# Rebalancing the depthwise 3x3 taps of the q/k phase among the tensor, scalar and vector engines, with a separate split for each channel tile

A Trainium2 kernel in raw Bass, reviewed for correctness before it was run.

## The reference

~~~python
import numpy as np
import jax
import jax.numpy as jnp
def _softmax(x, axis=-1):
    return jax.nn.softmax(x, axis=axis)
def _gelu(x):
    return jax.nn.gelu(x, approximate=True)
def _silu(x):
    return jax.nn.silu(x)
def _sigmoid(x):
    return jax.nn.sigmoid(x)
def _layernorm(x, axis=-1, eps=1e-5):
    m = jnp.mean(x, axis=axis, keepdims=True)
    v = jnp.var(x, axis=axis, keepdims=True)
    return (x - m) / jnp.sqrt(v + eps)
def _scatter_add(tgt, idx, src, axis=0):
    return tgt.at[idx].add(src)
def _segment_sum(src, seg, n):
    return jax.ops.segment_sum(src, seg, n)
kernel_name = 'mk_conv_preact_d2_conv_nhwc192_b1c6e3'
def setup_inputs(seed: int = 0):
    np.random.seed(seed)
    _w = jnp.asarray
    def _rec_inputs():
        import jax
        import jax.numpy as jnp
        _gk = jax.random.key(seed)
        x = -0.0002221 + 1 * jax.random.normal(jax.random.fold_in(_gk, 1), (2, 256, 256, 192), jnp.float32)
        return x
    x = _rec_inputs()
    def _L0_conv_setup():
        import jax, jax.numpy as jnp
        import numpy as np
        DN = ('NHWC', 'HWIO', 'NHWC')
        def _mdta(x, w_qkv, b_qkv, w_dw, b_dw, temperature, w_out, b_out):
            B, H, W, C = x.shape
            heads = temperature.shape[1]
            c = C // heads
            qkv = jax.lax.conv_general_dilated(x, w_qkv, (1, 1), 'SAME', dimension_numbers=DN) + b_qkv
            qkv = jax.lax.conv_general_dilated(qkv, w_dw, (1, 1), 'SAME', dimension_numbers=DN, feature_group_count=3 * C) + b_dw
            q, k, v = jnp.split(qkv, 3, axis=-1)
            def to_heads(t):
                return t.reshape(B, H * W, heads, c).transpose(0, 2, 3, 1)
            q, k, v = (to_heads(q), to_heads(k), to_heads(v))
            q = q / jnp.maximum(jnp.linalg.norm(q, axis=-1, keepdims=True), 1e-12)
            k = k / jnp.maximum(jnp.linalg.norm(k, axis=-1, keepdims=True), 1e-12)
            attn = jnp.einsum('bhcn,bhdn->bhcd', q, k) * temperature
            attn = jax.nn.softmax(attn, axis=-1)
            out = jnp.einsum('bhcd,bhdn->bhcn', attn, v)
            out = out.transpose(0, 3, 1, 2).reshape(B, H, W, C)
            out = jax.lax.conv_general_dilated(out, w_out, (1, 1), 'SAME', dimension_numbers=DN) + b_out
            return out
        key = jax.random.key(seed)
        ks = jax.random.split(key, 5)
        B, H, W, C = (2, 256, 256, 192)
        heads = 4
        x = jax.random.normal(ks[0], (B, H, W, C), dtype=jnp.float32)
        w_qkv = jax.random.normal(ks[1], (1, 1, C, 3 * C), dtype=jnp.float32) * 0.05
        b_qkv = jnp.zeros((3 * C,), dtype=jnp.float32)
        w_dw = jax.random.normal(ks[2], (3, 3, 1, 3 * C), dtype=jnp.float32) * 0.05
        b_dw = jnp.zeros((3 * C,), dtype=jnp.float32)
        temperature = jnp.ones((1, heads, 1, 1), dtype=jnp.float32)
        w_out = jax.random.normal(ks[3], (1, 1, C, C), dtype=jnp.float32) * 0.05
        b_out = jnp.zeros((C,), dtype=jnp.float32)
        return {'x': x, 'w_qkv': w_qkv, 'b_qkv': b_qkv, 'w_dw': w_dw, 'b_dw': b_dw, 'temperature': temperature, 'w_out': w_out, 'b_out': b_out}
    _L0_conv_all = _L0_conv_setup()
    _L0_conv_in = {k: v for k, v in _L0_conv_all.items() if k in ('w_qkv', 'b_qkv', 'w_dw', 'b_dw', 'temperature', 'w_out', 'b_out', )}
    del _L0_conv_all
    def _L1_conv_setup():
        import jax, jax.numpy as jnp
        import numpy as np
        from jax import lax
        DIM = 192
        def s6_scan(x, A, Bv, Cv, Dv, res_scale):
            N, L, C = x.shape
            h0 = jnp.zeros((N, C), dtype=x.dtype)
            dr = Dv + res_scale
            def step(h, xt):
                h = jnp.matmul(h, A) + Bv * xt
                y = Cv * h + dr * xt
                return (h, y)
            _, ys = lax.scan(step, h0, jnp.swapaxes(x, 0, 1))
            return jnp.swapaxes(ys, 0, 1)
        key = jax.random.key(seed)
        k1, k2, k3, k4, k5 = jax.random.split(key, 5)
        B, H, W, C = (8, 128, 128, DIM)
        x = jax.random.normal(k1, (B, H, W, C), dtype=jnp.float32)
        A = 0.05 * jax.random.normal(k2, (C, C), dtype=jnp.float32)
        Bv = jax.random.normal(k3, (C,), dtype=jnp.float32)
        Cv = jax.random.normal(k4, (C,), dtype=jnp.float32)
        Dv = jax.random.normal(k5, (C,), dtype=jnp.float32)
        res_scale = jnp.ones((1,), dtype=jnp.float32)
        return {'x': x, 'A': A, 'Bv': Bv, 'Cv': Cv, 'Dv': Dv, 'res_scale': res_scale}
    _L1_conv_all = _L1_conv_setup()
    _L1_conv_in = {k: v for k, v in _L1_conv_all.items() if k in ('A', 'Bv', 'Cv', 'Dv', 'res_scale', )}
    del _L1_conv_all
    return {
        "x": x,
        "L0_conv_w_qkv": _L0_conv_in["w_qkv"],
        "L0_conv_b_qkv": _L0_conv_in["b_qkv"],
        "L0_conv_w_dw": _L0_conv_in["w_dw"],
        "L0_conv_b_dw": _L0_conv_in["b_dw"],
        "L0_conv_temperature": _L0_conv_in["temperature"],
        "L0_conv_w_out": _L0_conv_in["w_out"],
        "L0_conv_b_out": _L0_conv_in["b_out"],
        "L1_conv_A": _L1_conv_in["A"],
        "L1_conv_Bv": _L1_conv_in["Bv"],
        "L1_conv_Cv": _L1_conv_in["Cv"],
        "L1_conv_Dv": _L1_conv_in["Dv"],
        "L1_conv_res_scale": _L1_conv_in["res_scale"],
    }
def reference(x, L0_conv_w_qkv, L0_conv_b_qkv, L0_conv_w_dw, L0_conv_b_dw, L0_conv_temperature, L0_conv_w_out, L0_conv_b_out, L1_conv_A, L1_conv_Bv, L1_conv_Cv, L1_conv_Dv, L1_conv_res_scale):
    import jax
    import jax.numpy as jnp
    def _L0_conv_ref(x, w_qkv, b_qkv, w_dw, b_dw, temperature, w_out, b_out):
        import jax, jax.numpy as jnp
        import numpy as np
        DN = ('NHWC', 'HWIO', 'NHWC')
        def _mdta(x, w_qkv, b_qkv, w_dw, b_dw, temperature, w_out, b_out):
            B, H, W, C = x.shape
            heads = temperature.shape[1]
            c = C // heads
            qkv = jax.lax.conv_general_dilated(x, w_qkv, (1, 1), 'SAME', dimension_numbers=DN) + b_qkv
            qkv = jax.lax.conv_general_dilated(qkv, w_dw, (1, 1), 'SAME', dimension_numbers=DN, feature_group_count=3 * C) + b_dw
            q, k, v = jnp.split(qkv, 3, axis=-1)
            def to_heads(t):
                return t.reshape(B, H * W, heads, c).transpose(0, 2, 3, 1)
            q, k, v = (to_heads(q), to_heads(k), to_heads(v))
            q = q / jnp.maximum(jnp.linalg.norm(q, axis=-1, keepdims=True), 1e-12)
            k = k / jnp.maximum(jnp.linalg.norm(k, axis=-1, keepdims=True), 1e-12)
            attn = jnp.einsum('bhcn,bhdn->bhcd', q, k) * temperature
            attn = jax.nn.softmax(attn, axis=-1)
            out = jnp.einsum('bhcd,bhdn->bhcn', attn, v)
            out = out.transpose(0, 3, 1, 2).reshape(B, H, W, C)
            out = jax.lax.conv_general_dilated(out, w_out, (1, 1), 'SAME', dimension_numbers=DN) + b_out
            return out
        return _mdta(x, w_qkv, b_qkv, w_dw, b_dw, temperature, w_out, b_out)
    def _L1_conv_ref(x, A, Bv, Cv, Dv, res_scale):
        import jax, jax.numpy as jnp
        import numpy as np
        from jax import lax
        DIM = 192
        def s6_scan(x, A, Bv, Cv, Dv, res_scale):
            N, L, C = x.shape
            h0 = jnp.zeros((N, C), dtype=x.dtype)
            dr = Dv + res_scale
            def step(h, xt):
                h = jnp.matmul(h, A) + Bv * xt
                y = Cv * h + dr * xt
                return (h, y)
            _, ys = lax.scan(step, h0, jnp.swapaxes(x, 0, 1))
            return jnp.swapaxes(ys, 0, 1)
        B, H, W, C = x.shape
        horiz = jnp.transpose(x, (0, 2, 1, 3)).reshape(B * W, H, C)
        y_h = s6_scan(horiz, A, Bv, Cv, Dv, res_scale).reshape(B, W, H, C)
        y_h = jnp.transpose(y_h, (0, 2, 1, 3))
        vert = x.reshape(B * H, W, C)
        y_v = s6_scan(vert, A, Bv, Cv, Dv, res_scale).reshape(B, H, W, C)
        dlen = min(H, W)
        idx = jnp.arange(dlen)
        diag_in = x[:, idx, idx, :]
        anti_in = x[:, idx, W - 1 - idx, :]
        diag_p = s6_scan(diag_in, A, Bv, Cv, Dv, res_scale)
        anti_p = s6_scan(anti_in, A, Bv, Cv, Dv, res_scale)
        zeros = jnp.zeros_like(x)
        diag_map = zeros.at[:, idx, idx, :].set(diag_p)
        anti_map = zeros.at[:, idx, W - 1 - idx, :].set(anti_p)
        return y_h + y_v + diag_map + anti_map
    def _gn(v, G=32, eps=1e-5):
        B_, H_, W_, C_ = v.shape
        g = v.reshape(B_, H_, W_, G, C_ // G)
        m = jnp.mean(g, axis=(1, 2, 4), keepdims=True)
        s = jnp.var(g, axis=(1, 2, 4), keepdims=True)
        return ((g - m) / jnp.sqrt(s + eps)).reshape(v.shape)
    def _ln_c(v, eps=1e-6):
        m = jnp.mean(v, axis=-1, keepdims=True)
        s = jnp.var(v, axis=-1, keepdims=True)
        return (v - m) / jnp.sqrt(s + eps)
    def _ln_t(v, eps=1e-5):
        m = jnp.mean(v, axis=-1, keepdims=True)
        s = jnp.var(v, axis=-1, keepdims=True)
        return (v - m) / jnp.sqrt(s + eps)
    def _to_tokens(v):
        B_, H_, W_, C_ = v.shape
        return v.reshape(B_, H_ * W_, C_)
    def _from_tokens(t, like):
        return t.reshape(like.shape)
    x = x + _L0_conv_ref(_gn(x), L0_conv_w_qkv, L0_conv_b_qkv, L0_conv_w_dw, L0_conv_b_dw, L0_conv_temperature, L0_conv_w_out, L0_conv_b_out)
    x = x + _L1_conv_ref(_gn(x), L1_conv_A, L1_conv_Bv, L1_conv_Cv, L1_conv_Dv, L1_conv_res_scale)
    return x
_drawn_inputs = setup_inputs
def setup_inputs(seed=0):
    import zlib
    import numpy as np
    out = dict(_drawn_inputs(seed))
    spreads = {'L0_conv_b_qkv': (0.0, 0.8),
     'L0_conv_b_dw': (0.0, 0.8),
     'L0_conv_temperature': (1.0, 0.6),
     'L0_conv_b_out': (0.0, 0.1)}
    factors = {'L0_conv_w_qkv': 5.416, 'L0_conv_w_dw': 5.417, 'L0_conv_w_out': 4.467}
    for name, (base, spread) in spreads.items():
        noise = np.random.default_rng([zlib.crc32(name.encode()), seed]).standard_normal(out[name].shape)
        drawn = base * np.exp(spread * noise) if base else spread * noise
        out[name] = jnp.asarray(drawn.astype(out[name].dtype))
    for name, factor in factors.items():
        out[name] = (out[name] * factor).astype(out[name].dtype)
    return out
~~~

## The kernel before

This version passed the check below.

Parts that the change does not touch are left out, as marked.

~~~python
import numpy as np
import concourse.bass as bass
from concourse import mybir
from contextlib import ExitStack
F32 = mybir.dt.float32
BF16 = mybir.dt.bfloat16
ALU = mybir.AluOpType
ACT = mybir.ActivationFunctionType
AX = mybir.AxisListType
C = 192
KC = 96
B = 2
R = 8
GROUP = 6
VEC_TAP, VEC_BQKV, VEC_BDW = 0, 9, 10
V_BV, V_CV, V_DV, V_BOUT, V_RES = range(5)
V_TEMP = 5
PSUM_BANK = 512
def group_norm_scale(nc, block, raw, mean_sq_ready, group_sum, tmp, scale, shift, gavg, eps, sems):
    s_avg, s_var, s_std, s_done = sems
    @block.tensor
    def _(pe):
# ... lines 23 to 25 left out
    def _(dve):
# ... lines 27 to 29 left out
        dve.wait_ge(s_done, 1)
        nc.vector.tensor_tensor(tmp[:, 4:8], tmp[:, 0:4], tmp[:, 0:4], ALU.mult).then_inc(s_done, 1)
        dve.wait_ge(s_done, 2)
        nc.vector.tensor_tensor(tmp[:, 8:12], g[:, :, 1], tmp[:, 4:8], ALU.subtract).then_inc(s_done, 1)
        dve.wait_ge(s_done, 3)
        nc.vector.tensor_scalar_add(tmp[:, 12:16], tmp[:, 8:12], eps).then_inc(s_var, 1)
        dve.wait_ge(s_std, 1)
        nc.vector.reciprocal(scale[:, :], tmp[:, 16:20]).then_inc(s_done, 1)
        dve.wait_ge(s_done, 4)
        nc.vector.scalar_tensor_tensor(shift[:, :], tmp[:, 0:4], -1.0, scale[:, :], ALU.mult, ALU.mult).then_inc(s_done, 1)
        dve.wait_ge(s_done, 5)
    @block.scalar
# ... lines 42 to 44 left out
def build(nc, x_cm, x_px, w_qkv, w_out, a_mat, vec128, vec96, vec_scan, select, gavg_d, mask_d, x1_d, part_d, out, H, W):
    NPX = R * W
    UNITS = NPX // PSUM_BANK
    UR = PSUM_BANK // W
    NCH = H // R
    PT = NPX // 128
    YW = W + 2
    HT = W // 128
# ... lines 53 to 58 left out
    def sb(ctx, name, shape, dt=F32):
        return ctx.enter_context(nc.sbuf_tensor(unique(name), shape, dt))
    def pb(ctx, name, shape):
        return ctx.enter_context(nc.psum_tensor(unique(name), shape, F32))
    live = []
    def sem(name):
        live.append(nc.alloc_semaphore(name=unique("s_" + name)))
# ... lines 66 to 75 left out
    with outer:
# ... lines 77 to 93 left out
        with ExitStack() as conv:
# ... lines 95 to 103 left out
            stats_phase(nc, sb, pb, sem, loop,
                NPX=NPX, UNITS=UNITS, NCH=NCH, x_cm=x_cm, x_in=x_in, acc=acc, y=y, sel=sel, gavg=gavg, mask=mask,
# ... lines 106 to 120 left out
            v_phase(nc, sb, pb, sem, loop,
                NPX=NPX, UNITS=UNITS, UR=UR, NCH=NCH, PT=PT, H=H, W=W, x_cm=x_cm, x_px=x_px, x1_d=x1_d, x_in=x_in,
# ... lines 123 to 125 left out
        with ExitStack() as scan:
            co = {n: sb(scan, n, [128, 3]) for n in ("u_mul", "u_add", "e_mul", "e_add", "d_mul", "d_add", "c_tmp", "c_base")}
            co["scale_shift"] = sb(scan, "scale_shift", [128, 3, 2])
            scan_coefficients(nc, sb, pb, sem,
                H=H, W=W, x1_sq=x1_sq, x1_mean=x1_mean, v96=v96, v_scan=v_scan, sel=sel, gavg=gavg, scale=scale2, shift=shift2, gn_tmp=gn_tmp,
# ... lines 131 to 135 left out
def stats_phase(nc, sb, pb, sem, loop, *, NPX, UNITS, NCH, x_cm, x_in, acc, y, sel, gavg, mask, v128, v96, v_scan,
# ... lines 137 to 140 left out
    NS = len(slots)
# ... lines 142 to 145 left out
    with ExitStack() as ctx:
# ... lines 147 to 149 left out
        with nc.Block() as block:
# ... lines 151 to 174 left out
            def _(dve):
                for b in range(B):
                    def body(i, first, last):
                        for s in range(NS):
                            dve.wait_ge(s_load[s], 32 * (b * (NCH // NS) + i + 1))
                            for k in range(2):
                                for u in range(UNITS):
                                    ins = nc.vector.bn_stats(
                                        stats[b][:, k, bass.ds((NS * i + s) * UNITS + u, 1), :].rearrange("p a c -> p (a c)"),
                                        slots[s][k][:, u * 512:(u + 1) * 512])
                            ins.then_inc(s_used, 1)
# ... lines 186 to 190 left out
                dve.wait_ge(s_dve, 4)
                nc.vector.tensor_tensor(moments[:, :, 0], mv[:, :, 0], mv[:, :, 0], ALU.mult).then_inc(s_dve, 1)
                dve.wait_ge(s_dve, 5)
                nc.vector.tensor_tensor(moments[:, :, 1], mv[:, :, 1], moments[:, :, 0], ALU.add).then_inc(s_dve, 1)
                dve.wait_ge(s_dve, 6)
                nc.vector.tensor_copy(moments[:, :, 0], mv[:, :, 0]).then_inc(s_mom, 1)
        with nc.Block() as block:
            group_norm_scale(nc, block, moments, (s_mom, 1), ps, gn_tmp, scale, shift, gavg, 1e-5, gn_sems)
        s_bias, s_fold = sem("p1_bias"), sem("p1_fold")
        with nc.Block() as block:
            @block.tensor
            def _(pe):
                for j in range(4):
                    for k in range(2):
                        nc.tensor.matmul(ps[:, 2 * j:2 * j + 2], wraw[:, k, 128 * j:128 * j + 128], shift[:, 2 * k:2 * k + 2],
                                         start=(k == 0), stop=(k == 1))
                for b in range(B):
                    for k in range(2):
                        ins = nc.tensor.matmul(ps[64 * b:64 * b + 64, 8:9], wraw[:, k, 512:576], shift[:, 2 * k + b:2 * k + b + 1],
                                               start=(k == 0), stop=(k == 1))
                ins.then_inc(s_bias, 1)
            @block.vector
            def _(dve):
                for b in range(B):
                    for k in range(2):
                        nc.vector.tensor_scalar(wfold[b][:, k, :], wraw[:, k, :], scale[:, 2 * k + b:2 * k + b + 1], None,
                                                ALU.mult).then_inc(s_fold, 1)
                dve.wait_ge(s_bias, 1)
                for j in range(4):
                    nc.vector.tensor_scalar(bias_y[:, j, :], ps[:, 2 * j:2 * j + 2], v128[:, j, VEC_BQKV:VEC_BQKV + 1], None,
                                            ALU.add).then_inc(s_fold, 1)
                nc.vector.tensor_tensor(bias_yc[:, :], ps[:, 8:9], v128[:, 4, VEC_BQKV:VEC_BQKV + 1], ALU.add).then_inc(s_fold, 1)
                dve.wait_ge(s_fold, 9)
PE_TAPS = ((0, 0), (0, 1))
DVE_TAPS = tuple((dy, dx) for dy in range(3) for dx in range(3) if (dy, dx) not in PE_TAPS)
def qk_phase(nc, sb, pb, sem, loop, *, b, NPX, UNITS, UR, NCH, PT, H, W, x_cm, x_in, y, acc, wfold, bias_y, v128, ident,
             gram, sq_norm):
    NU = 3 * UNITS
    NT = len(DVE_TAPS)
    p = f"qk{b}_"
    s_row0, s_diag = sem(p + "row0"), sem(p + "diag")
    s_load = [sem(f"{p}load{s}") for s in range(2)]
    s_y, s_yev = sem(p + "y_ready"), sem(p + "y_evicted")
    s_edge = sem(p + "edge_rows")
    s_tap, s_acc = sem(p + "taps_ready"), sem(p + "acc_started")
    s_dw = sem(p + "dw_ops")
    s_t, s_tev = sem(p + "transposed"), sem(p + "transposed_evicted")
    s_gram, s_gadd, s_sq = sem(p + "gram_tile"), sem(p + "gram_added"), sem(p + "squared")
    with ExitStack() as ctx:
        x_row0 = sb(ctx, "x_row0", [KC, 2, W])
        diag = sb(ctx, "diag", [128, 3, len(PE_TAPS), 128])
        qk_t = [sb(ctx, f"qk_t{s}", [128, 384]) for s in range(4)]
        junk = sb(ctx, "junk", [128, NPX], BF16)
        y_ps = [pb(ctx, f"y_ps{s}", [128, 512]) for s in range(2)]
        tap_ps = [pb(ctx, f"tap_ps{s}", [128, 512]) for s in range(2)]
        t_ps = [pb(ctx, f"t_ps{s}", [128, 512]) for s in range(2)]
        gram_ps = [pb(ctx, f"gram_ps{s}", [128, 512]) for s in range(2)]
        tiles_after = [range(u * PT // NU, (u + 1) * PT // NU) for u in range(NU)]
        def yview(t, dy, dx, r0, rows):
            return t[:, dy + r0:dy + r0 + rows, dx:dx + W]
        with nc.Block() as block:
            @block.sync
            def _(sp):
                src = x_cm[b].rearrange("(k c) n -> c k n", k=2)
                sp.dma_start(x_row0[:, :, :], src[:, :, 0:W]).then_inc(s_row0, 16)
                def body(i, first, last):
                    for s in range(2):
                        if not first:
                            sp.wait_ge(s_y, 3 + NU * (2 * i + s - 1))
                        sp.dma_start(x_in[s][:, :, :], src[:, :, bass.ds((2 * i + s) * NPX + W, NPX)]).then_inc(s_load[s], 16)
                loop(sp, NCH // 2, body)
            @block.gpsimd
            def _(pool):
                for j in range(3):
                    nc.gpsimd.memset(y[0][j][:, 0, :], 0.0).then_inc(s_edge, 1)
                pool.wait_ge(s_yev, 3 + NU * NCH)
                for j in range(3):
                    nc.gpsimd.memset(y[1][j][:, R + 1, :], 0.0).then_inc(s_edge, 1)
            @block.tensor
            def _(pe):
# ... lines 271 to 275 left out
                def conv_unit(c, s, u, skip_wait):
                    if not skip_wait:
                        pe.wait_ge(s_yev, NU * c + u + 3 - 1)
                    project(u // UNITS, u % UNITS, y_ps[(u + 3) % 2], x_in[s], 512)
                def transpose_tile(c, s, t, skip_wait):
                    if not skip_wait:
                        pe.wait_ge(s_tev, PT * c + t - 1)
                    for j in range(3):
                        ins = nc.tensor.transpose(t_ps[t % 2][:, 128 * j:128 * j + 128], acc[s][j][:, 128 * t:128 * t + 128], ident)
                    ins.then_inc(s_t, 1)
                def gram_tile(c, s, t):
                    pe.wait_ge(s_tev, PT * c + t + 1)
                    for hp in range(2):
                        ins = nc.tensor.matmul(gram_ps[s][0:KC, KC * hp:KC * hp + KC], qk_t[t % 4][:, KC * hp:KC * hp + KC],
                                               qk_t[t % 4][:, C + KC * hp:C + KC * hp + KC], start=(t == 0 and hp == 0),
                                               stop=(t == PT - 1 and hp == 1), skip_group_check=True)
                    ins.then_inc(s_gram, 1)
                def gram_step(c, s, t, first):
                    transpose_tile(c, s, t, first and t < 2)
                    if t >= 2:
                        gram_tile(c, s, t - 2)
                def gram_begin(c, early):
                    pe.wait_ge(s_dw, 3 * NT * (c + 1))
                    if not early:
                        pe.wait_ge(s_gadd, c)
                def taps(c, s, first):
                    for u in range(NU):
                        j, q = u // UNITS, u % UNITS
                        if q == 0:
                            pe.wait_ge(s_yev, 3 + NU * c + UNITS * (j + 1))
                        if u == 0:
                            pe.wait_ge(s_edge, 3 * (c + 1))
                        if not (first and u < 2):
                            pe.wait_ge(s_acc, NU * c + u - 1)
                        for n, (dy, dx) in enumerate(PE_TAPS):
                            ins = nc.tensor.matmul(tap_ps[u % 2][:, :], diag[:, j, n, :], yview(y[s][j], dy, dx, q * UR, UR),
                                                   start=(n == 0), stop=(n == len(PE_TAPS) - 1))
                        ins.then_inc(s_tap, 1)
                pe.wait_ge(s_row0, 16)
                for j in range(3):
                    if j == 2:
                        pe.wait_ge(s_yev, 1)
                    project(j, 0, y_ps[j % 2], x_row0, W)
                pe.wait_ge(s_load[0], 16)
                for u in range(NU):
                    conv_unit(0, 0, u, False)
                pe.wait_ge(s_diag, 3 * len(PE_TAPS))
                taps(0, 0, True)
                def body(i, first, last):
                    for s in range(2):
                        c = 2 * i + s
                        has_next = not (last and s == 1)
                        has_prev = not (first and s == 0)
                        step(c, i, s, has_next, has_prev, first and s == 1, first)
                def step(c, i, s, has_next, has_prev, prev_first, early):
                    if has_next:
                        pe.wait_ge(s_load[1 - s], 16 * (i + 1 + s))
                    if has_prev:
                        gram_begin(c - 1, early)
                    for u in range(NU):
                        if has_next:
                            conv_unit(c + 1, 1 - s, u, False)
                        if has_prev:
                            for t in tiles_after[u]:
                                gram_step(c - 1, 1 - s, t, prev_first)
                    if has_prev:
                        for t in (PT - 2, PT - 1):
                            gram_tile(c - 1, 1 - s, t)
                    if has_next:
                        taps(c + 1, 1 - s, False)
                loop(pe, NCH // 2, body)
                gram_begin(NCH - 1, False)
                for t in range(PT):
                    gram_step(NCH - 1, 1, t, False)
                for t in (PT - 2, PT - 1):
                    gram_tile(NCH - 1, 1, t)
            @block.scalar
            def _(act):
                def evict_y(c, s, u):
                    j, q = u // UNITS, u % UNITS
                    act.wait_ge(s_y, 3 + NU * c + u + 1)
                    nc.scalar.activation(y[s][j][:, 2 + q * UR:2 + q * UR + UR, 1:W + 1],
                                         y_ps[(u + 3) % 2][:, :].rearrange("p (r w) -> p r w", w=W), ACT.Identity,
                                         bias=bias_y[:, j, b:b + 1]).then_inc(s_yev, 1)
                def evict_t(c, t, first_use):
                    act.wait_ge(s_t, PT * c + t + 1)
                    if not (first_use and t < 4):
                        act.wait_ge(s_gram, PT * c + t - 3)
                    nc.scalar.activation(qk_t[t % 4][:, :], t_ps[t % 2][:, 0:384], ACT.Copy).then_inc(s_tev, 1)
                def evict_taps(c, s):
                    for u in range(NU):
                        j, q = u // UNITS, u % UNITS
                        act.wait_ge(s_tap, NU * c + u + 1)
                        nc.scalar.activation(acc[s][j][:, q * 512:(q + 1) * 512], tap_ps[u % 2][:, :], ACT.Identity,
                                             bias=v128[:, j, VEC_BDW:VEC_BDW + 1]).then_inc(s_acc, 1)
                def squares(c, s, tiles=range(3)):
                    act.wait_ge(s_dw, 3 * NT * (c + 1))
                    for j in tiles:
                        act.wait_ge(s_sq, 3 * c + j)
                        nc.scalar.activation(junk[:, :], acc[s][j][:, :], ACT.Square,
                                             accum_out=sq_norm[:, j, bass.ds(c, 1)]).then_inc(s_sq, 1)
                for j in range(3):
                    act.wait_ge(s_y, j + 1)
                    nc.scalar.activation(y[0][j][:, 1, 1:W + 1], y_ps[j % 2][:, 0:W], ACT.Identity,
                                         bias=bias_y[:, j, b:b + 1]).then_inc(s_yev, 1)
                for u in range(NU):
                    evict_y(0, 0, u)
                evict_taps(0, 0)
                def body(i, first, last):
                    for s in range(2):
                        c = 2 * i + s
                        has_next = not (last and s == 1)
                        has_prev = not (first and s == 0)
                        if has_next:
                            if has_prev:
                                act.wait_ge(s_dw, 3 * NT * c)
                            act.wait_ge(s_yev, 3 + NU * (c + 1))
                            for j in range(3):
                                nc.scalar.activation(y[1 - s][j][:, 0:2, 1:W + 1], y[s][j][:, R:R + 2, 1:W + 1], ACT.Copy).then_inc(s_edge, 1)
                        for u in range(NU):
                            if has_next:
                                evict_y(c + 1, 1 - s, u)
                            if has_prev:
                                for t in tiles_after[u]:
                                    evict_t(c - 1, t, first and s == 1)
                                if u % UNITS == 1:
                                    squares(c - 1, 1 - s, (u // UNITS,))
                        if has_next:
                            if has_prev:
                                act.wait_ge(s_t, PT * c)
                                act.wait_ge(s_sq, 3 * c)
                            evict_taps(c + 1, 1 - s)
                loop(act, NCH // 2, body)
                squares(NCH - 1, 1)
                for t in range(PT):
                    evict_t(NCH - 1, t, False)
            @block.vector
            def _(dve):
                for j in range(3):
                    for n, (dy, dx) in enumerate(PE_TAPS):
                        tap = 3 * dy + dx
                        nc.vector.tensor_scalar(diag[:, j, n, :], ident, v128[:, j, VEC_TAP + tap:VEC_TAP + tap + 1], None,
                                                ALU.mult).then_inc(s_diag, 1)
                nc.vector.memset(gram[:, :, :], 0.0).then_inc(s_gadd, 1)
                def add_gram(c, s):
                    dve.wait_ge(s_gram, PT * (c + 1))
                    dve.wait_ge(s_gadd, c + 1)
                    nc.vector.tensor_tensor(gram[:, :, :], gram_ps[s][0:KC, 0:C].rearrange("p (a n) -> p a n", a=2), gram[:, :, :],
                                            ALU.add).then_inc(s_gadd, 1)
                def body(i, first, last):
                    for s in range(2):
                        c = 2 * i + s
                        dve.wait_ge(s_edge, 3 * (c + 1) + (3 if last and s == 1 else 0))
                        for n, (dy, dx) in enumerate(DVE_TAPS):
                            for j in range(3):
                                if n == 0:
                                    dve.wait_ge(s_acc, NU * c + UNITS * (j + 1))
                                else:
                                    dve.wait_ge(s_dw, 3 * NT * c + 3 * (n - 1) + j + 1)
                                tap = 3 * dy + dx
                                a = acc[s][j][:, :].rearrange("p (r w) -> p r w", w=W)
                                nc.vector.scalar_tensor_tensor(a, yview(y[s][j], dy, dx, 0, R),
                                                               v128[:, j, VEC_TAP + tap:VEC_TAP + tap + 1], a,
                                                               ALU.mult, ALU.add).then_inc(s_dw, 1)
                            if n == 1 and not first:
                                add_gram(c - 2, s)
                loop(dve, NCH // 2, body)
                add_gram(NCH - 2, 0)
                add_gram(NCH - 1, 1)
                dve.wait_ge(s_gadd, NCH + 1)
def attention_phase(nc, sb, pb, sem, *, b, NCH, gram, sq_norm, sel, mask, v96, wout, mix_a, mix_c):
    p = f"at{b}_"
    s_dve, s_root, s_norm, s_exp, s_mix = sem(p + "dve"), sem(p + "root"), sem(p + "norms"), sem(p + "exp"), sem(p + "mix")
    s_nsq, s_rn, s_neg, s_prob = sem(p + "norm_sq"), sem(p + "rnorm"), sem(p + "neg_max"), sem(p + "probs")
    with ExitStack() as ctx:
        nsq = sb(ctx, "nsq", [128, 3])
        root = sb(ctx, "root", [128, 3])
        rn = sb(ctx, "rn", [128, 3])
        ones = sb(ctx, "at_ones", [128, KC])
        rn_rows = sb(ctx, "rn_rows", [128, 3, KC])
        rq = sb(ctx, "rq", [KC, 2])
        rk = sb(ctx, "rk", [KC, 2, KC])
        logit = sb(ctx, "logit", [KC, 2, KC])
        top = sb(ctx, "top", [KC, 2])
        neg = sb(ctx, "neg", [KC, 2])
        prob = sb(ctx, "prob", [KC, 2, KC])
# ... lines 462 to 468 left out
        with nc.Block() as block:
# ... lines 470 to 492 left out
            def _(dve):
# ... lines 494 to 510 left out
                for hp in range(2):
# ... lines 512 to 514 left out
                    link(nc.vector.reduce_max(top[:, hp:hp + 1], logit[:, hp, :], AX.X))
                nc.vector.tensor_scalar(neg[:, :], top[:, :], -1.0, None, ALU.mult).then_inc(s_neg, 1)
                dve.wait_ge(s_exp, 2)
                link(nc.vector.reciprocal(rtotal[:, :], total[:, :]))
                for hp in range(2):
                    nc.vector.tensor_scalar(prob[:, hp, :], prob[:, hp, :], rtotal[:, hp:hp + 1], None, ALU.mult).then_inc(s_prob, 1)
                dve.wait_ge(s_mix, 1)
                for dst, src in ((slice(0, C), slice(0, C)),) if b == 0 else ((slice(0, C - 128), slice(128, C)),
# ... lines 523 to 525 left out
V_TAPS = tuple((dy, dx) for dy in range(3) for dx in range(3) if (dy, dx) != (0, 0))
def v_phase(nc, sb, pb, sem, loop, *, NPX, UNITS, UR, NCH, PT, H, W, x_cm, x_px, x1_d, x_in, y, acc, wfold, bias_y,
            bias_yc, v128, mix_a, mix_c, x1_sq, x1_mean, moments, sel):
    NU = 3 * UNITS
    NT = len(V_TAPS)
    HPX = NPX // 2
    HU = UNITS // 2
    QT = PT // 2
    MU = B * PT // 2
    QM = QT // 2
# ... lines 536 to 542 left out
    with ExitStack() as ctx:
# ... lines 544 to 559 left out
        with nc.Block() as block:
# ... lines 561 to 610 left out
            def _(pool):
                nc.gpsimd.memset(ones[:, :], 1.0).then_inc(s_one, 1)
                for j in range(3):
                    nc.gpsimd.memset(y[0][j][:, 0, :], 0.0).then_inc(s_edge, 1)
                pool.wait_ge(s_yev, 4 + NU * NCH)
                for j in range(3):
                    nc.gpsimd.memset(y[1][j][:, R + 1, :], 0.0).then_inc(s_edge, 1)
            @block.tensor
            def _(pe):
# ... lines 620 to 630 left out
                def conv_unit(c, n):
                    pe.wait_ge(s_yev, NU * c + n + 4 - 1)
                    h, q, j = order[n]
                    project(j, y_ps[n % 2], x_half[h], q * 512, 512)
# ... lines 635 to 655 left out
                def mix_begin(c, early):
                    pe.wait_ge(s_dw, 3 * NT * (c + 1))
                    if not early:
                        pe.wait_ge(s_sadd, c)
# ... lines 660 to 664 left out
                for n in range(4):
                    if n >= 2:
                        pe.wait_ge(s_yev, n - 1)
                    project(n % 3, y_ps[n % 2], x_row0, 0, W)
                pe.wait_ge(s_one, 1)
# ... lines 670 to 698 left out
            def _(act):
                def bias(j):
                    return bias_y[:, 3, j:j + 1] if j < 2 else bias_yc[:, :]
                def taps(j):
                    return 3 if j < 2 else 4
                def evict_y(c, s, n):
# ... lines 705 to 707 left out
                    nc.scalar.activation(y[s][j][:, r0:r0 + UR, 1:W + 1], y_ps[n % 2][:, :].rearrange("p (r w) -> p r w", w=W),
                                         ACT.Identity, bias=bias(j)).then_inc(s_yev, 1)
                def square(c, m, early):
                    quarter, b, px0, r = image_of(m)
# ... lines 712 to 715 left out
                for n in range(4):
                    act.wait_ge(s_y, n + 1)
                    nc.scalar.activation(y[0][n % 3][:, 1, 1:W + 1], y_ps[n % 2][:, 0:W], ACT.Identity, bias=bias(n % 3)).then_inc(s_yev, 1)
                for n in range(NU):
                    evict_y(0, 0, n)
                def body(i, first, last):
                    for s in range(2):
# ... lines 723 to 725 left out
                        if not first:
                            act.wait_ge(s_mix, MU * (c - 1))
                        act.wait_ge(s_edge, 3 * (c + 1) + (0 if has_next else 3))
                        act.wait_ge(s_yev, 4 + NU * (c + 1))
                        for j in range(3):
                            nc.scalar.activation(acc[s][j][:, :].rearrange("p (r w) -> p r w", w=W), y[s][j][:, 0:R, 0:W],
                                                 ACT.Identity, scale=v128[:, taps(j), VEC_TAP:VEC_TAP + 1],
                                                 bias=v128[:, taps(j), VEC_BDW:VEC_BDW + 1]).then_inc(s_acc, 1)
                        if has_next and has_prev:
                            act.wait_ge(s_dw, 3 * NT * c)
                        if has_next:
                            for j in range(3):
                                nc.scalar.activation(y[1 - s][j][:, 0:2, 1:W + 1], y[s][j][:, R:R + 2, 1:W + 1], ACT.Copy).then_inc(s_edge, 1)
                        for n in range(NU):
                            if has_next:
# ... lines 741 to 748 left out
            def _(dve):
                nc.vector.memset(x1_sq[:, :], 0.0).then_inc(s_sadd, 1)
                def add_residual(c, m):
# ... lines 752 to 755 left out
                    x = res[quarter][:, 2 * r:2 * r + 2, :]
                    nc.vector.tensor_tensor(x, mix_ps[m % 4][:, 0:2 * C].rearrange("p (t c) -> p t c", t=2), x, ALU.add).then_inc(s_x1, 1)
                def add_sums(c, s):
                    dve.wait_ge(s_st, MU * (c + 1))
                    dve.wait_ge(s_sadd, c + 1)
                    nc.vector.tensor_tensor(x1_sq[:, :], st_ps[s][0:KC, 0:4], x1_sq[:, :], ALU.add).then_inc(s_sadd, 1)
                steps = 3 * NT
                mix_at = [[m for m in range(MU) if 6 + m * (steps - 7) // MU == n] for n in range(steps)]
                def body(i, first, last):
                    for s in range(2):
                        c = 2 * i + s
                        has_prev = not (first and s == 0)
                        for n, (dy, dx) in enumerate(V_TAPS):
                            for j in range(3):
                                if n == 0:
                                    dve.wait_ge(s_acc, 3 * c + j + 1)
                                else:
                                    dve.wait_ge(s_dw, 3 * NT * c + 3 * (n - 1) + j + 1)
                                tap = VEC_TAP + 3 * dy + dx
                                a = acc[s][j][:, :].rearrange("p (r w) -> p r w", w=W)
                                total = v_sums[:, j, bass.ds(c, 1)] if n == NT - 1 else None
                                nc.vector.scalar_tensor_tensor(a, y[s][j][:, dy:dy + R, dx:dx + W],
                                                               v128[:, 3 if j < 2 else 4, tap:tap + 1], a,
                                                               ALU.mult, ALU.add, accum_out=total).then_inc(s_dw, 1)
                                if has_prev:
                                    for m in mix_at[3 * n + j]:
# ... lines 782 to 792 left out
        with nc.Block() as block:
# ... lines 794 to 814 left out
            def _(dve):
                nc.vector.tensor_reduce(v_total[:, :], v_sums[:, :, :], AX.X, ALU.add).then_inc(s_total, 1)
                dve.wait_ge(s_vmean, 1)
                nc.vector.tensor_copy(x1_mean[:, :], st_ps[0][0:KC, 0:4]).then_inc(s_raw, 1)
# ... lines 819 to 822 left out
                nc.vector.scalar_tensor_tensor(x1_mean[:, :], x1_mean[:, :], 1.0 / (H * W), moments[:, :, 0],
                                               ALU.mult, ALU.add).then_inc(s_mean, 1)
                dve.wait_ge(s_mean, 3)
def scan_coefficients(nc, sb, pb, sem, *, H, W, x1_sq, x1_mean, v96, v_scan, sel, gavg, scale, shift, gn_tmp,
                      moments, co):
    s_mom, s_dve = sem("p2_mom"), sem("p2_dve")
# ... lines 829 to 894 left out
T = 8
def scan_phase(nc, sb, pb, sem, loop, *, along_w, H, W, HT, x1_d, part_d, out, amat, v_scan, co, ident):
    N = W if along_w else W + 2
    LO = C - 128
    p = "w_" if along_w else "h_"
    G = 4
    PAIRS = T // 2
# ... lines 902 to 916 left out
    with ExitStack() as ctx:
# ... lines 918 to 946 left out
        if not along_w:
            with nc.Block() as block:
# ... lines 949 to 964 left out
                def _(act):
                    for d in range(2):
                        for j in range(3):
                            act.wait_ge(s_dxt, 3 * d + j + 1)
                            src = x_ps[j][:, 0:H]
                            nc.scalar.activation(u_diag[:, j, :, d], src, ACT.Identity, scale=co["u_mul"][:, j:j + 1],
                                                 bias=co["u_add"][:, j:j + 1]).then_inc(s_dev, 1)
                            nc.scalar.activation(e_diag[:, j, :, d], src, ACT.Identity, scale=co["d_mul"][:, j:j + 1],
                                                 bias=co["d_add"][:, j:j + 1]).then_inc(s_dev, 1)
        with nc.Block() as block:
            @block.sync
# ... lines 976 to 1067 left out
            def _(act):
                def make_u(i, P, j):
                    q = P % PAIRS
                    act.wait_ge(s_xt, 3 * (PAIRS * i + P) + j + 1)
                    if not (isinstance(i, int) and PAIRS * i + P < PAIRS):
                        before = PAIRS * i + P - PAIRS
                        act.wait_ge(s_h_wide if j < 2 else s_h_shared, 2 * before + 2)
                        if along_w:
                            act.wait_ge(s_zt, HT * (2 * before + 2))
                    src = x_ps[j][:, 0:2 * W].rearrange("p (t n) -> p t n", t=2)
                    ins = nc.scalar.activation(u[:, j, 2 * q:2 * q + 2, 0:W], src, ACT.Identity, scale=co["u_mul"][:, j:j + 1],
# ... lines 1079 to 1104 left out
            def _(dve):
                def wide_state(i, t, first):
                    pair = PAIRS * i + t // 2
                    dve.wait_ge(s_mm_wide, T * i + t + 1)
                    if t % 2 == 0:
# ... lines 1110 to 1114 left out
                        if not first:
                            dve.wait_ge(s_z, 3 * (pair - PAIRS) + 3)
                    nc.vector.tensor_tensor(hs[:, 0:2, t, :], wide_ps[:, :, 0:N], u[:, 0:2, t, :], ALU.add).then_inc(s_h_wide, 1)
                def shared_state(i, t):
                    dve.wait_ge(s_mm_shared, T * i + t + 1)
                    if t % 2 == 0:
                        dve.wait_ge(s_u, 3 * (PAIRS * i + t // 2) + 3)
                    nc.vector.tensor_tensor(hs[:, 2, t, :], shared_ps[:, 0:N], u[:, 2, t, :], ALU.add).then_inc(s_h_shared, 1)
                def make_z(i, P, j, early):
                    q = P % PAIRS
                    dve.wait_ge(s_h_wide if j < 2 else s_h_shared, 2 * (PAIRS * i + P) + 2)
                    cv = v_scan[:, j, V_CV:V_CV + 1]
                    src = hs[:, j, 2 * q:2 * q + 2, 0:W]
                    dst = z[:, j, 2 * q:2 * q + 2, :]
                    if along_w:
                        nc.vector.scalar_tensor_tensor(dst, src, cv, dst, ALU.mult, ALU.add).then_inc(s_z, 1)
                    else:
                        if not early and j == 0:
                            dve.wait_ge(s_zt, HT * (2 * (PAIRS * i + P - PAIRS) + 2))
                        nc.vector.tensor_scalar(dst, src, cv, None, ALU.mult).then_inc(s_z, 1)
                def add_part(i, t):
                    slot = (t // G) % 2
                    for h in range(HT):
# ... lines 1138 to 1140 left out
                        dst = step_tile(os[slot], t % G, h)
                        nc.vector.tensor_tensor(dst, pixels_first(h), dst, ALU.add).then_inc(s_out, 1)
                def diag_in(i):
                    nc.vector.tensor_scalar(u[:, :, :, W:W + 2], u_diag[:, :, bass.ds(T * i, T), :], 1.0, None, ALU.mult).then_inc(s_dcol, 1)
                def diag_out(i):
                    dve.wait_ge(s_h_wide, T * (i + 1))
                    dve.wait_ge(s_h_shared, T * (i + 1))
                    for j in range(3):
                        nc.vector.tensor_scalar(z_diag[:, j, bass.ds(T * i, T), :], hs[:, j, :, W:W + 2], v_scan[:, j, V_CV:V_CV + 1],
                                                None, ALU.mult).then_inc(s_dz, 1)
                if not along_w:
                    diag_in(0)
# ... lines 1153 to 1173 left out
        if not along_w:
            s_fix = [sem("fix_" + n) for n in ("sum", "load", "zt", "add", "store")]
            s_sum, s_fload, s_fzt, s_add, s_fst = s_fix
            with nc.Block() as block:
# ... lines 1178 to 1190 left out
                def _(dve):
                    nc.vector.tensor_tensor(z_diag[:, :, :, :], z_diag[:, :, :, :], e_diag[:, :, :, :], ALU.add).then_inc(s_sum, 1)
                    dve.wait_ge(s_fload, 16 * B * 2 * HT)
                    for d in range(2):
                        for h in range(HT):
                            dve.wait_ge(s_fzt, HT * d + h + 1)
                            dst = px_diag[:, d, h, :].rearrange("p (b c) -> p b c", b=B)
                            nc.vector.tensor_tensor(dst, pixels_first(h), dst, ALU.add).then_inc(s_add, 1)
                @block.tensor
                def _(pe):
# ... lines 1201 to 1208 left out
def kernel(x, L0_conv_w_qkv, L0_conv_b_qkv, L0_conv_w_dw, L0_conv_b_dw, L0_conv_temperature, L0_conv_w_out, L0_conv_b_out,
# ... lines 1210 to 1228 left out
    A = np.asarray(L1_conv_A)
# ... lines 1230 to 1246 left out
    aps = {k: nc.dram_tensor(k, list(v.shape), F32, kind="ExternalInput").ap() for k, v in inputs.items()}
    x1_d = nc.dram_tensor("x1_d", [H * W, B * C], F32, kind="Internal").ap()
    part_d = nc.dram_tensor("part_d", [B, H * W, C], F32, kind="Internal").ap()
    out = nc.dram_tensor("out", [B, H * W, C], F32, kind="ExternalOutput").ap()
# ... lines 1251 to 1254 left out
~~~

## The change

The q/k phase used to give two depthwise taps of every 128-channel tile to the tensor engine and the other seven to the vector engine. The new split depends on the tile: tile 0 has three taps on the tensor engine, tile 1 has two, and tile 2 has none, its first tap being a scaled and biased activation on the scalar engine straight from `y`. The vector engine still runs 21 operations per chunk, now in a staggered order from `dve_order()` that starts with tile 2, whose accumulator is ready first. The semaphore counts are restated through `NDW`, `NTU` and `NA`.

~~~diff
--- before.py
+++ after.py
@@ -220,14 +220,24 @@
                     nc.vector.tensor_scalar(bias_y[:, j, :], ps[:, 2 * j:2 * j + 2], v128[:, j, VEC_BQKV:VEC_BQKV + 1], None,
                                             ALU.add).then_inc(s_fold, 1)
                 nc.vector.tensor_tensor(bias_yc[:, :], ps[:, 8:9], v128[:, 4, VEC_BQKV:VEC_BQKV + 1], ALU.add).then_inc(s_fold, 1)
                 dve.wait_ge(s_fold, 9)
-PE_TAPS = ((0, 0), (0, 1))
-DVE_TAPS = tuple((dy, dx) for dy in range(3) for dx in range(3) if (dy, dx) not in PE_TAPS)
+ALL_TAPS = tuple((dy, dx) for dy in range(3) for dx in range(3))
+PE_TAPS = (ALL_TAPS[:3], ALL_TAPS[:2], ())
+DVE_TAPS = (ALL_TAPS[3:], ALL_TAPS[2:], ALL_TAPS[1:])
+def dve_order():
+    rounds = max(len(taps) for taps in DVE_TAPS)
+    ops = [(j, DVE_TAPS[j][n - rounds + len(DVE_TAPS[j])]) for n in range(rounds) for j in range(3)
+           if n >= rounds - len(DVE_TAPS[j])]
+    return [(j, tap, max((m for m in range(n) if ops[m][0] == j), default=None)) for n, (j, tap) in enumerate(ops)]
 def qk_phase(nc, sb, pb, sem, loop, *, b, NPX, UNITS, UR, NCH, PT, H, W, x_cm, x_in, y, acc, wfold, bias_y, v128, ident,
              gram, sq_norm):
     NU = 3 * UNITS
-    NT = len(DVE_TAPS)
+    order = dve_order()
+    NDW = len(order)
+    NTU = 2 * UNITS
+    NA = NTU + 1
+    pe_taps = [(j, tap) for j in range(3) for tap in PE_TAPS[j]]
     p = f"qk{b}_"
     s_row0, s_diag = sem(p + "row0"), sem(p + "diag")
     s_load = [sem(f"{p}load{s}") for s in range(2)]
     s_y, s_yev = sem(p + "y_ready"), sem(p + "y_evicted")
@@ -237,9 +247,9 @@
     s_t, s_tev = sem(p + "transposed"), sem(p + "transposed_evicted")
     s_gram, s_gadd, s_sq = sem(p + "gram_tile"), sem(p + "gram_added"), sem(p + "squared")
     with ExitStack() as ctx:
         x_row0 = sb(ctx, "x_row0", [KC, 2, W])
-        diag = sb(ctx, "diag", [128, 3, len(PE_TAPS), 128])
+        diag = sb(ctx, "diag", [128, len(pe_taps), 128])
         qk_t = [sb(ctx, f"qk_t{s}", [128, 384]) for s in range(4)]
         junk = sb(ctx, "junk", [128, NPX], BF16)
         y_ps = [pb(ctx, f"y_ps{s}", [128, 512]) for s in range(2)]
         tap_ps = [pb(ctx, f"tap_ps{s}", [128, 512]) for s in range(2)]
@@ -294,23 +304,23 @@
                     transpose_tile(c, s, t, first and t < 2)
                     if t >= 2:
                         gram_tile(c, s, t - 2)
                 def gram_begin(c, early):
-                    pe.wait_ge(s_dw, 3 * NT * (c + 1))
+                    pe.wait_ge(s_dw, NDW * (c + 1))
                     if not early:
                         pe.wait_ge(s_gadd, c)
                 def taps(c, s, first):
-                    for u in range(NU):
+                    for u in range(NTU):
                         j, q = u // UNITS, u % UNITS
                         if q == 0:
                             pe.wait_ge(s_yev, 3 + NU * c + UNITS * (j + 1))
                         if u == 0:
                             pe.wait_ge(s_edge, 3 * (c + 1))
                         if not (first and u < 2):
-                            pe.wait_ge(s_acc, NU * c + u - 1)
-                        for n, (dy, dx) in enumerate(PE_TAPS):
-                            ins = nc.tensor.matmul(tap_ps[u % 2][:, :], diag[:, j, n, :], yview(y[s][j], dy, dx, q * UR, UR),
-                                                   start=(n == 0), stop=(n == len(PE_TAPS) - 1))
+                            pe.wait_ge(s_acc, NA * c + (u if u >= 2 else u - 1))
+                        for n, (dy, dx) in enumerate(PE_TAPS[j]):
+                            ins = nc.tensor.matmul(tap_ps[u % 2][:, :], diag[:, pe_taps.index((j, (dy, dx))), :],
+                                                   yview(y[s][j], dy, dx, q * UR, UR), start=(n == 0), stop=(n == len(PE_TAPS[j]) - 1))
                         ins.then_inc(s_tap, 1)
                 pe.wait_ge(s_row0, 16)
                 for j in range(3):
                     if j == 2:
@@ -318,9 +328,9 @@
                     project(j, 0, y_ps[j % 2], x_row0, W)
                 pe.wait_ge(s_load[0], 16)
                 for u in range(NU):
                     conv_unit(0, 0, u, False)
-                pe.wait_ge(s_diag, 3 * len(PE_TAPS))
+                pe.wait_ge(s_diag, len(pe_taps))
                 taps(0, 0, True)
                 def body(i, first, last):
                     for s in range(2):
                         c = 2 * i + s
@@ -361,16 +371,21 @@
                     act.wait_ge(s_t, PT * c + t + 1)
                     if not (first_use and t < 4):
                         act.wait_ge(s_gram, PT * c + t - 3)
                     nc.scalar.activation(qk_t[t % 4][:, :], t_ps[t % 2][:, 0:384], ACT.Copy).then_inc(s_tev, 1)
-                def evict_taps(c, s):
-                    for u in range(NU):
+                def start_acc(c, s):
+                    act.wait_ge(s_edge, 3 * (c + 1))
+                    act.wait_ge(s_yev, 3 + NU * (c + 1))
+                    nc.scalar.activation(acc[s][2][:, :].rearrange("p (r w) -> p r w", w=W), y[s][2][:, 0:R, 0:W],
+                                         ACT.Identity, scale=v128[:, 2, VEC_TAP:VEC_TAP + 1],
+                                         bias=v128[:, 2, VEC_BDW:VEC_BDW + 1]).then_inc(s_acc, 1)
+                    for u in range(NTU):
                         j, q = u // UNITS, u % UNITS
-                        act.wait_ge(s_tap, NU * c + u + 1)
+                        act.wait_ge(s_tap, NTU * c + u + 1)
                         nc.scalar.activation(acc[s][j][:, q * 512:(q + 1) * 512], tap_ps[u % 2][:, :], ACT.Identity,
                                              bias=v128[:, j, VEC_BDW:VEC_BDW + 1]).then_inc(s_acc, 1)
                 def squares(c, s, tiles=range(3)):
-                    act.wait_ge(s_dw, 3 * NT * (c + 1))
+                    act.wait_ge(s_dw, NDW * (c + 1))
                     for j in tiles:
                         act.wait_ge(s_sq, 3 * c + j)
                         nc.scalar.activation(junk[:, :], acc[s][j][:, :], ACT.Square,
                                              accum_out=sq_norm[:, j, bass.ds(c, 1)]).then_inc(s_sq, 1)
@@ -379,17 +394,17 @@
                     nc.scalar.activation(y[0][j][:, 1, 1:W + 1], y_ps[j % 2][:, 0:W], ACT.Identity,
                                          bias=bias_y[:, j, b:b + 1]).then_inc(s_yev, 1)
                 for u in range(NU):
                     evict_y(0, 0, u)
-                evict_taps(0, 0)
+                start_acc(0, 0)
                 def body(i, first, last):
                     for s in range(2):
                         c = 2 * i + s
                         has_next = not (last and s == 1)
                         has_prev = not (first and s == 0)
                         if has_next:
                             if has_prev:
-                                act.wait_ge(s_dw, 3 * NT * c)
+                                act.wait_ge(s_dw, NDW * c)
                             act.wait_ge(s_yev, 3 + NU * (c + 1))
                             for j in range(3):
                                 nc.scalar.activation(y[1 - s][j][:, 0:2, 1:W + 1], y[s][j][:, R:R + 2, 1:W + 1], ACT.Copy).then_inc(s_edge, 1)
                         for u in range(NU):
@@ -403,20 +418,18 @@
                         if has_next:
                             if has_prev:
                                 act.wait_ge(s_t, PT * c)
                                 act.wait_ge(s_sq, 3 * c)
-                            evict_taps(c + 1, 1 - s)
+                            start_acc(c + 1, 1 - s)
                 loop(act, NCH // 2, body)
                 squares(NCH - 1, 1)
                 for t in range(PT):
                     evict_t(NCH - 1, t, False)
             @block.vector
             def _(dve):
-                for j in range(3):
-                    for n, (dy, dx) in enumerate(PE_TAPS):
-                        tap = 3 * dy + dx
-                        nc.vector.tensor_scalar(diag[:, j, n, :], ident, v128[:, j, VEC_TAP + tap:VEC_TAP + tap + 1], None,
-                                                ALU.mult).then_inc(s_diag, 1)
+                for n, (j, (dy, dx)) in enumerate(pe_taps):
+                    tap = VEC_TAP + 3 * dy + dx
+                    nc.vector.tensor_scalar(diag[:, n, :], ident, v128[:, j, tap:tap + 1], None, ALU.mult).then_inc(s_diag, 1)
                 nc.vector.memset(gram[:, :, :], 0.0).then_inc(s_gadd, 1)
                 def add_gram(c, s):
                     dve.wait_ge(s_gram, PT * (c + 1))
                     dve.wait_ge(s_gadd, c + 1)
@@ -425,20 +438,18 @@
                 def body(i, first, last):
                     for s in range(2):
                         c = 2 * i + s
                         dve.wait_ge(s_edge, 3 * (c + 1) + (3 if last and s == 1 else 0))
-                        for n, (dy, dx) in enumerate(DVE_TAPS):
-                            for j in range(3):
-                                if n == 0:
-                                    dve.wait_ge(s_acc, NU * c + UNITS * (j + 1))
-                                else:
-                                    dve.wait_ge(s_dw, 3 * NT * c + 3 * (n - 1) + j + 1)
-                                tap = 3 * dy + dx
-                                a = acc[s][j][:, :].rearrange("p (r w) -> p r w", w=W)
-                                nc.vector.scalar_tensor_tensor(a, yview(y[s][j], dy, dx, 0, R),
-                                                               v128[:, j, VEC_TAP + tap:VEC_TAP + tap + 1], a,
-                                                               ALU.mult, ALU.add).then_inc(s_dw, 1)
-                            if n == 1 and not first:
+                        for n, (j, (dy, dx), before) in enumerate(order):
+                            if before is None:
+                                dve.wait_ge(s_acc, NA * c + 1 + (UNITS * (j + 1) if j < 2 else 0))
+                            else:
+                                dve.wait_ge(s_dw, NDW * c + before + 1)
+                            tap = VEC_TAP + 3 * dy + dx
+                            a = acc[s][j][:, :].rearrange("p (r w) -> p r w", w=W)
+                            nc.vector.scalar_tensor_tensor(a, yview(y[s][j], dy, dx, 0, R), v128[:, j, tap:tap + 1], a,
+                                                           ALU.mult, ALU.add).then_inc(s_dw, 1)
+                            if n == 5 and not first:
                                 add_gram(c - 2, s)
                 loop(dve, NCH // 2, body)
                 add_gram(NCH - 2, 0)
                 add_gram(NCH - 1, 1)
~~~

## The check

The check is the build for the chip, then a run in the instruction-level simulator with its race detector on. The run must end, and the outputs must be finite and agree with the reference within bounds. The ways it can end:

A. it passes
B. a data race: two accesses to the same memory (SBUF, PSUM or DRAM) that nothing orders, a PSUM bank conflict among them
C. a semaphore race: a wait that different increments can meet, or an increment or clear that is not ordered with a wait and can change what the wait sees
D. deadlock or hang: instructions wait on each other for ever, whether the build finds the cycle, the simulator stops, or the run times out
E. NaN or inf turns up in an output or on the way
F. wrong values: finite, but they differ from the reference by more than the check allows
G. a read of memory that was never written or still holds another tile's data, or an access out of bounds
H. the build refuses the kernel: no space, an operand or instruction that the hardware rules do not allow, or a check of the builder such as low-precision accumulation
I. the chip stops the program with an error

## The review, before the run

Sizes: W = 256, R = 8, NPX = 2048, UNITS = 4, NU = 12, PT = 16, NCH = 32. The change gives NTU = 8 and NA = 9.

**Tap coverage.** Tile 0 has PE taps 0-2 and DVE taps 3-8. Tile 1 has PE 0-1 and DVE 2-8. Tile 2 has ACT tap 0 and DVE 1-8. Each tap runs once. The bias enters once per tile, through `VEC_BDW` in `start_acc`.

**`dve_order()`.** There are eight rounds. Round 0 holds j=2, round 1 holds j=1 and j=2, and rounds 2-7 hold all three, so NDW = 1 + 2 + 18 = 21. The first index into each tuple is 0 (for j=0, 2-8+6). `before` can be 0, and the code tests `before is None`, so operation 2 correctly waits for `NDW * c + 1`. Each in-place update waits for the previous one on the same tile. The Trainium skill's VectorE page says program order alone does not make such a read safe.

**`s_acc`, the riskiest count.** ACT increments it once for tile 2, then eight times for tap units, so unit u completes at 9c+u+2.
- DVE waits for 9c+1 (j=2), 9c+9 (j=1) and 9c+5 (j=0). These match the ends of the three parts.
- PE reuses `tap_ps[u % 2]`. For u >= 2 it needs unit u-2, at 9c+u, which is the code's value. For u = 0 it needs unit 6 of the last chunk, at 9(c-1)+8 = 9c-1. For u = 1 it needs unit 7, at 9c. Both equal `NA * c + u - 1`. Eight units is even, so the bank parity carries over.
- `s_tap` has eight increments per chunk against `NTU * c + u + 1`.

**The new ACT read of `y[s][2]`.** `start_acc` waits for `s_edge` at 3(c+1) and `s_yev` at 3+12(c+1). These cover the edge rows, the first image row and all evictions of the chunk. The border column was set before this phase, and the old PE tap (0,0) read it too. A later overwrite of the slot follows `act.wait_ge(s_dw, NDW * c)`, and DVE reached that count only after `s_acc`.

**Last chunk.** The pool engine zeroes row `R + 1` = 9 of `y[1][j]` once `s_yev` reaches 387, with three more `s_edge` increments. The ACT read and all PE taps have dy = 0 and touch rows 0-7, so they share no bytes with it. ACT waits for 96, the value PE already waited for. The pool's extra increments follow chunk 31's evictions, which ACT issues after its own 96th-count edge copies, so they cannot stand in for them. DVE reads row 9 and still waits for 99. This is the place deserving the least trust for a semaphore race, but the PE wait in the passing version has the same shape.

**Writing `acc[s][2]`.** Before `start_acc(c + 1, 1 - s)`, ACT has waited for `s_dw` at 21c, `s_t` at 16c and `s_sq` at 3c. DVE, the transposes and the squares of chunk c-1 are finished. The rearranged output covers all 2048 columns, so nothing is unwritten.

**PE ordering.** `taps` no longer waits for tile 2's evictions, but it no longer reads tile 2. DVE's tile-2 reads follow ACT's full `s_yev` wait.

**Gram.** `n == 5` falls after six operations, where the old `n == 1` round ended. `s_gadd` counts are unchanged, and `add_gram(c - 2, s)` needs only PE work from step c-1.

**Deadlock.** ACT's new waits are on its own earlier increments, plus the pool's initial memsets. In the prologue PE waits for `s_acc` at u from u = 2, while ACT needs only `s_tap` units up to u-2 to supply it. No cycle.

**Build.** `diag` shrinks from six to five 128-column blocks, with five `s_diag` increments and a wait for five. The activation with pointer scale and bias has the form already used in `v_phase`. The dx=2 view ends at column 258 = W+2. No new semaphore or PSUM tile.

**Numerics.** The fp32 sum is only reordered.

Chances: A 93%, B 2%, C 1.5%, D 1%, E 0.3%, F 1%, G 0.4%, H 0.6%, I 0.2%.
Forecast: A.

## The result

The version passed the check.

## Which parts matter

Each of these was run through the same check:

- the change without its part at lines 302 to 322 (from `for u in range(NU):`) of the kernel before: was refused by the build ("ValueError: too many values to unpack (expected 2) /   line 114, in build: qk_phase(nc, sb, pb, sem, loop, /   line 279, in qk_phase: @block.tensor")

## Why

The check passed, so the new counts hold in the simulator. The arithmetic below is why, by reading. Figures use W = 256, UNITS = 4, NU = 12, PT = 16, NCH = 32, and the new NTU = 8, NA = 9, NDW = 21.

**The `tap_ps` banks.** Two PSUM tiles take eight units per chunk. Within chunk c, `s_acc` rises once for tile 2 and then once per unit, so unit v is evicted at 9c + v + 2. PE may rewrite a bank for unit u >= 2 once unit u-2 is out, at 9c + u. For u = 0 and 1 it needs units 6 and 7 of the chunk before, at 9c - 1 and 9c. `pe.wait_ge(s_acc, NA * c + (u if u >= 2 else u - 1))` gives exactly these values. Keeping `u - 1` for every u would let PE write a bank while unit u-2 was still to be read (not run). Using `u` for the first two would only wait longer: tile 2's start in `start_acc` waits on no `s_tap` (not run).

**ACT's tap start now reads `y`.** The old `evict_taps` took its data from PSUM; on ACT only the edge copies read `y`, at rows 8 and 9. `start_acc` reads rows 0 to 7 of `y[s][2]`, which in this phase the edge copies, the pool's first memset, the first-row eviction and `evict_y` write. `act.wait_ge(s_edge, 3 * (c + 1))` and `act.wait_ge(s_yev, 3 + NU * (c + 1))` cover those writers. Several of them are ACT's own earlier instructions; dropping the waits would leave the first chunk's read of the pool's row with no wait at all (not run).

**`acc[s][2]` is now written first.** The caller holds `start_acc(c + 1, 1 - s)` behind `s_dw` at 21c, `act.wait_ge(s_t, PT * c)` and `act.wait_ge(s_sq, 3 * c)`. These are the ends of chunk c-1's taps, transposes and squares, the last users of that slot.

**The vector chain.** `dve_order()` yields 1 + 2 + 6 * 3 = 21 operations. The first on each tile waits for 9c + 1, 9c + 9 or 9c + 5 (tiles 2, 1, 0). Every later one waits for its predecessor on the same tile through `NDW * c + before + 1`. The test `before is None` matters, because `before` is 0 for the second operation on tile 2. A truth test would have sent that operation to the `s_acc` wait, already met, leaving no wait between the last write of `a` and its read of it (not run).

**Last chunk.** The pool clears row 9 of `y[1]` after `s_yev` reaches 387. The tensor and scalar taps all have dy = 0 and stop at row 7. DVE, which reads row 9, still waits for 99 on `s_edge`.

**Numbers.** Each tile sums nine taps and one bias: 3 + 6, 2 + 7 and 1 + 8. The terms are the same; the order of the fp32 additions and the engine that computes some of the terms change.

**The run with a part left out.** Without the tensor engine's tap loop and `s_diag` wait (the hunk at lines 302 to 322) the build stopped with "too many values to unpack (expected 2)". The old loop `for n, (dy, dx) in enumerate(PE_TAPS)` met `PE_TAPS[0]`, now a tuple of three taps. This shows that the hunk is bound to the new shape of the table. It decides nothing about the wait values inside the hunk, since the build ended before any wait ran. No run isolates the two new ACT waits, the `s_acc` formula or the `before` test, and neither run says whether the new split is faster.

## On a chip

By the code, ACT's reads and PE's writes of each `tap_ps` bank are kept apart by `s_tap` and `s_acc`, which is what the Trainium skill's PSUM page asks for, since the chip raises an error on a collision instead of stalling. Nothing shown is a chip run, so the balance of work among the three engines and the gain in time stay open.

## The review in hindsight

The forecast was right. What decided it was working out `s_acc` as a running count with the extra tile-2 increment in front ("unit u completes at 9c+u+2"), and then checking both branches of PE's wait, including the carry from one chunk to the next. The review also followed the new read, ACT's of `y[s][2]`, to its writers and to the later overwrite behind `NDW * c`, and it noticed that `before` can be 0.

For a semaphore race it placed least trust in the last chunk's `s_edge` count and closed it with numbers: 96 is reached by the pool's first memsets and ACT's own copies, and the pool's last three increments come only after `s_yev` reaches 387. No flaw that bears on the outcome is seen. The run with the hunk left out adds nothing the review needed, because it failed on tuple unpacking.

## What to carry to other kernels

When a change gives tiles unequal shares of work, recount every shared semaphore from its increments in issue order, and check the first uses of each chunk apart from the rest, because an extra increment in front shifts them differently. When an engine gains a new read of a buffer that it also writes, list all the writers, that engine's own earlier instructions included, and find a wait, an explicit drain or an all-engine barrier that covers each; the Trainium skill's VectorE page warns that program order on one engine does not make a read after a write safe. A left-out hunk that fails while the build is still tracing proves only that the parts depend on each other, not that their wait values are right.
